# A change to a kernel

A Trainium2 kernel in Tile for eight cores. Each change is traced through the code before it is run; then its result is given, and at the end why.

## The inputs

From the reference program:

~~~python
kernel_name = 'mk_hybrid_d1_jaxref_r8_44caf8'
~~~

The reference program's inputs, by name, type and shape, before any split over the cores:

~~~text
L0_attn_a_x: bfloat16 [4, 256, 256]
L0_attn_a_wq: bfloat16 [256, 3072]
L0_attn_a_wkv_a: bfloat16 [256, 128]
L0_attn_a_wkv_b: bfloat16 [64, 4096]
L0_attn_a_wo: bfloat16 [2048, 256]
L0_attn_a_kv_norm_w: bfloat16 [64]
L0_attn_b_Wq: bfloat16 [256, 256]
L0_attn_b_Wk: bfloat16 [256, 256]
L0_attn_b_Wv: bfloat16 [256, 256]
L0_attn_b_Wo: bfloat16 [256, 256]
L0_ffn_gate_w: bfloat16 [60, 256]
L0_ffn_shared_gate_w: bfloat16 [1, 256]
L0_ffn_w13: bfloat16 [60, 352, 256]
L0_ffn_w2: bfloat16 [60, 256, 176]
L0_ffn_se_gate_up_w: bfloat16 [1408, 256]
L0_ffn_se_down_w: bfloat16 [256, 704]
~~~

## The kernel

This version passes the check below.

~~~python
import numpy as np
import ml_dtypes
import concourse.bass as bass
from concourse import mybir
from concourse.libnrt import TRN2_NUM_CORES_PER_NODE
from concourse.replica_groups import get_cc_xor_peer_info
BF = mybir.dt.bfloat16
F32 = mybir.dt.float32
F16 = mybir.dt.float16
I32 = mybir.dt.int32
ALU = mybir.AluOpType
ACT = mybir.ActivationFunctionType
AX = mybir.AxisListType
RG = [list(range(8))]
NEG = -1.0e30
PADV = -1.0e35
CAP = 28
SL = CAP // 2
SR = 8 * SL
NV = 64
EMPTY = (44, 60)
def input_shard_spec():
    return {
        "L0_attn_a_x": (("core_a", "core_b"), None, None),
    }
def _tables():
    bf = ml_dtypes.bfloat16
    t = np.arange(256, dtype=np.float64)
    def cs(dim):
        inv = 1.0 / 10000.0 ** (np.arange(0, dim, 2, dtype=np.float64) / dim)
        f = np.outer(t, inv)
        emb = np.concatenate([f, f], -1)
        c, s = np.cos(emb), np.sin(emb)
        s[:, : dim // 2] *= -1.0
        return c, s
    c64, s64 = cs(64)
    c16, s16 = cs(16)
    tab = np.concatenate([c64, s64], -1)
    tabT = np.concatenate([np.tile(c16.T, (8, 1)), np.tile(s16.T, (8, 1))], -1)
    tabT = np.concatenate([tabT, tabT * 16.0 ** -0.5], -1)
    q = np.arange(256)[:, None]
    k = np.arange(256)[None, :]
    mask = np.where(k <= q, 0.0, NEG)
    return tab.astype(np.float16), tabT.astype(np.float16), mask.astype(bf)
def kernel(tc, ins, outs):
    nc = tc.nc
    tab_np, tabT_np, mask_np = _tables()
    tabT_d = nc.inline_tensor(tabT_np, name="rope_tab_t")
    tab_d = nc.inline_tensor(tab_np, name="rope_tab")
    mask_d = nc.inline_tensor(mask_np, name="cmask")
    ins = {k: v[tuple(slice(None) for _ in v.shape)] for k, v in ins.items()}
    x_d = ins["L0_attn_a_x"]
    V, S, G, PE = nc.vector, nc.scalar, nc.gpsimd, nc.tensor
    ORDERED = {mybir.EngineType.PE, mybir.EngineType.DVE, mybir.EngineType.Activation}
    SC = 192.0 ** -0.5
    with tc.sbuf_pool(name="const", bufs=1) as cp, tc.sbuf_pool(name="work", bufs=2) as wp, \
            tc.psum_pool(name="ps", bufs=8) as pp, tc.tile_pool(name="dr", bufs=1, space=bass.MemoryType.DRAM) as dp:
        def ps(shape, dt=F32):
            return pp.tile(shape, dt, name="ps", tag="ps")
        flip = [0]
        def evac(out, in_, eng=None, scale=None):
            if eng is None:
                eng = "v" if flip[0] % 2 == 0 else "s"
                flip[0] += 1
            if eng == "v":
                if scale is None:
                    V.tensor_copy(out, in_)
                else:
                    V.tensor_scalar(out, in_, scale, None, ALU.mult)
            else:
                S.activation(out, in_, ACT.Copy, scale=1.0 if scale is None else scale)
        xk = cp.tile([128, 2, 256], BF, name="xk")
        nc.sync.dma_start(out=xk[:], in_=x_d[0].rearrange("(t p) d -> p t d", p=128))
        wkb = cp.tile([128, 8, 128], BF, name="wkb")
        wvz = cp.tile([128, 16, 128], BF, name="wvz")
        wkvb_v = ins["L0_attn_a_wkv_b"].rearrange("l (j two c) -> l j two c", two=2, c=256)
        wkva = cp.tile([128, 2, 128], BF, name="wkva")
        nc.sync.dma_start(out=wkva[:], in_=ins["L0_attn_a_wkv_a"].rearrange("(k p) c -> p k c", p=128))
        wq = cp.tile([128, 2, 3072], BF, name="wq")
        wq_v = ins["L0_attn_a_wq"].rearrange("(k p) c -> p k c", p=128)
        nc.sync.dma_start(out=wq[:, :, 0:768], in_=wq_v[:, :, 0:768])
        nc.sync.dma_start(out=wq[:, :, 768:1536], in_=wq_v[:, :, 768:1536])
        tabk = cp.tile([128, 2, 128], F16, name="tabk")
        nc.sync.dma_start(out=tabk[:], in_=tab_d[:, 0:128].rearrange("(t p) c -> p t c", p=128))
        nw = cp.tile([128, 64], BF, name="nw")
        nc.sync.dma_start(out=nw[:], in_=ins["L0_attn_a_kv_norm_w"].partition_broadcast(128))
        for par in range(2):
            nc.sync.dma_start(out=wkb[par * 64:par * 64 + 64], in_=wkvb_v[:, :, par, 0:128])
        for i in range(2, 4):
            nc.sync.dma_start(out=wq[:, :, i * 768:(i + 1) * 768], in_=wq_v[:, :, i * 768:(i + 1) * 768])
        pid = nc.sync.partition_id()
        half = nc.sync.snap(pid % 2)
        est = nc.s_assert_within(nc.sync.snap(pid * 8 - ((pid + 1) // 8) * 4), 0, 52)
        half_v = nc.vector.snap(nc.vector.partition_id() % 2)
        own = bass.ds(half * 128, 128)
        other = bass.ds(nc.s_assert_within(nc.sync.snap(128 - half * 128), 0, 128), 128)
        mask = cp.tile([128, 256], BF, name="mask")
        nc.sync.dma_start(out=mask[:], in_=mask_d[own, :])
        wvz_v = wvz[:].rearrange("p (j two) c -> p j two c", two=2)
        G.memset(wvz_v[0:64, :, 1, :], 0.0)
        G.memset(wvz_v[64:128, :, 0, :], 0.0)
        for par in range(2):
            nc.sync.dma_start(out=wvz_v[par * 64:par * 64 + 64, :, par, :], in_=wkvb_v[:, :, par, 128:256])
        xo = cp.tile([128, 256], BF, name="xo")
        nc.sync.dma_start(out=xo[:], in_=x_d[0, own, :])
        wo = cp.tile([128, 16, 256], BF, name="wo")
        nc.sync.dma_start(out=wo[:], in_=ins["L0_attn_a_wo"].rearrange("(h p) c -> p h c", p=128))
        gwn = cp.tile([65, 256], BF, name="gwn")
        V.memset(gwn[32:64], 0.0)
        gw_d = ins["L0_ffn_gate_w"]
        gw_v = gw_d[0:56, :].rearrange("(S g j) d -> g S j d", g=4, j=2)
        for g in range(4):
            n = 7 if g < 2 else 6
            nc.sync.dma_start(out=gwn[16 * g:16 * g + 2 * n], in_=gw_v[g, 0:n])
            nc.sync.dma_start(out=gwn[16 * g + 14:16 * g + 16], in_=gw_d[52 + 2 * g:54 + 2 * g, :])
        nc.sync.dma_start(out=gwn[64:65], in_=ins["L0_ffn_shared_gate_w"][:, :])
        sdn = cp.tile([128, 2, 704], BF, name="sdn")
        nc.sync.dma_start(out=sdn[:], in_=ins["L0_ffn_se_down_w"].rearrange("(k p) i -> p k i", p=128))
        w13T = cp.tile([128, 2, 2816], BF, name="w13T")
        w2A = cp.tile([128, 1, 2048], BF, name="w2A")
        w2B = cp.tile([128, 1, 2048], BF, name="w2B")
        seT = cp.tile([128, 2, 1408], BF, name="seT")
        sdT = cp.tile([128, 6, 256], BF, name="sdT")
        wbT = cp.tile([128, 2, 4, 256], BF, name="wbT")
        nc.sync.dma_start_transpose(out=w13T[:], in_=ins["L0_ffn_w13"].rearrange("e i d -> (e i) d")[bass.ds(est * 352, 2816)])
        nc.sync.dma_start_transpose(out=seT[:], in_=ins["L0_ffn_se_gate_up_w"])
        w2_v = ins["L0_ffn_w2"].rearrange("e h i -> (e h) i")
        nc.sync.dma_start_transpose(out=w2A[:], in_=w2_v[bass.ds(est * 256, 2048), 0:128])
        nc.sync.dma_start_transpose(out=w2B[:], in_=w2_v[bass.ds(est * 256, 2048), 48:176])
        wbn = cp.tile([128, 4, 2, 256], BF, name="wbn")
        for i, n in enumerate(("Wq", "Wk", "Wv", "Wo")):
            nc.sync.dma_start(out=wbn[:, i], in_=ins["L0_attn_b_" + n].rearrange("(k p) c -> p k c", p=128))
        tbk = cp.tile([128, 2, 256], F16, name="tbk")
        tbk_v = tabT_d[:, 0:512].rearrange("p (a t) -> p a t", a=2)
        maskb = cp.tile([128, 256], BF, name="maskb")
        for i, rows in enumerate((own, other)):
            nc.sync.dma_start(out=tbk[:, :, i * 128:i * 128 + 128], in_=tbk_v[:, :, rows])
            nc.sync.dma_start(out=maskb[:, i * 128:i * 128 + 128], in_=mask_d[own, rows])
        tbq = cp.tile([128, 2, 128], F16, name="tbq")
        nc.sync.dma_start(out=tbq[:], in_=tabT_d[:, 512:1024].rearrange("p (a t) -> p a t", a=2)[:, :, own])
        ident = cp.tile([128, 128], BF, name="ident")
        identh = cp.tile([128, 128], F16, name="identh")
        identf = cp.tile([128, 128], F32, name="identf")
        dz = cp.tile([128, 512], BF, name="dz")
        V.memset(dz[:], 0.0)
        with tc.high_priority():
            G.memset(identf[:], 0.0)
            G.affine_select(out=identf[:], in_=identf[:], compare_op=ALU.not_equal, fill=1.0, base=0,
                            pattern=[[-1, 128]], channel_multiplier=1)
        def keep_warm(n):
            t = ps([128, 512])
            for _ in range(n):
                PE.matmul(t[:], dz[:, 0:128], dz[:], start=True, stop=True)
        def rstd(var_ap, scale, eps, n, tag):
            r = wp.tile([128, n], F32, name="rstd" + tag, tag="rstd" + tag)
            assert scale == 1.0
            V.tensor_scalar(r[:], var_ap, eps, None, ALU.add)
            G.tensor_tensor(r[:], r[:], mhalf[:, 0:n], ALU.pow)
            return r
        def layernorm(outs_, ins_, tag):
            n = len(ins_)
            st = [wp.tile([128, 6], F32, name="lnst" + tag) for _ in range(n)]
            mv = [wp.tile([128, 2], F32, name="lnmv" + tag) for _ in range(n)]
            r = []
            for i, a in enumerate(ins_):
                V.bn_stats(st[i][:], a)
                V.bn_aggr(mv[i][:], st[i][:])
                r.append(rstd(mv[i][:, 1:2], 1.0, 1e-5, 1, "ln" + tag))
            for i, (o, a) in enumerate(zip(outs_, ins_)):
                V.tensor_scalar(o, a, mv[i][:, 0:1], r[i][:], ALU.subtract, ALU.mult)
        mhalf = cp.tile([128, 2], F32, name="mhalf")
        kcat = cp.tile([128, 2, 130], BF, name="kcat")
        with tc.high_priority():
            G.memset(mhalf[:], -0.5)
            G.memset(kcat[:, :, 128:129], 1.0)
        def rms_factor(kvc):
            ss = wp.tile([128, 2], F32, name="ss")
            junk = wp.tile([128, 2, 64], F32, name="junk")
            for t in range(2):
                S.activation(junk[:, t], kvc[:, t, 0:64], ACT.Square, scale=0.125, accum_out=ss[:, t:t + 1])
            V.tensor_scalar(ss[:], ss[:], 1e-6, None, ALU.add)
            rk = wp.tile([128, 2], F32, name="rk")
            return rk, G.tensor_tensor(rk[:], ss[:], mhalf[:], ALU.pow)
        xn = cp.tile([128, 2, 256], F16, name="xn")
        xnT = cp.tile([128, 2, 2, 128], F16, name="xnT")
        xoT = cp.tile([128, 2, 128], F16, name="xoT")
        wkbT = cp.tile([128, 1024], BF, name="wkbT")
        kT = cp.tile([128, 256], BF, name="kT")
        qn = cp.tile([128, 16, 128], BF, name="qn")
        qcat = cp.tile([128, 16, 128], BF, name="qcat")
        qcT = cp.tile([128, 16, 128], BF, name="qcT")
        wq_h = wq[:].rearrange("p k (h c) -> p k h c", c=192)
        def q_nope(g):
            t = ps([128, 4, 128])
            for i in range(4):
                h = 4 * g + i
                for k in range(2):
                    PE.matmul(t[:, i], wq_h[:, k, h, 0:128], xoT[:, k], start=(k == 0), stop=(k == 1))
            evac(qn[:, 4 * g:4 * g + 4], t[:], "s", scale=SC)
        def q_rope(g):
            t = ps([128, 8, 64])
            for k in range(2):
                PE.matmul(t[:], xoT[:, k], wq_h[:, k, 8 * g:8 * g + 8, 128:192], start=(k == 0), stop=(k == 1))
            qr = wp.tile([128, 8, 64], BF, name="qr")
            evac(qr[:], t[:], "s", scale=SC)
            return qr
        def rope_q(g, qr):
            r1 = wp.tile([128, 8, 64], BF, name="r1")
            r2 = wp.tile([128, 8, 64], BF, name="r2")
            V.tensor_tensor(r1[:], qr[:], tabk[:, bass.ds(half_v, 1), 0:64].to_broadcast([128, 8, 64]), ALU.mult)
            V.tensor_tensor(r2[:, :, 0:32], qr[:, :, 32:64], tabk[:, bass.ds(half_v, 1), 64:96].to_broadcast([128, 8, 32]), ALU.mult)
            V.tensor_tensor(r2[:, :, 32:64], qr[:, :, 0:32], tabk[:, bass.ds(half_v, 1), 96:128].to_broadcast([128, 8, 32]), ALU.mult)
            V.tensor_tensor(qcat[:, 8 * g:8 * g + 8, 0:64], r1[:], r2[:], ALU.add)
        def q_lat(g):
            t = ps([128, 8, 64])
            for i in range(8):
                h = 8 * g + i
                PE.matmul(t[:, i], qn[:, h], wkbT[:, h * 64:(h + 1) * 64], start=True, stop=True)
            evac(qcat[:, 8 * g:8 * g + 8, 64:128], t[:], "s")
        def q_tr(g):
            t = ps([128, 8, 128], BF)
            for i in range(8):
                PE.transpose(t[:, i], qcat[:, 8 * g + i], ident[:])
            evac(qcT[:, 8 * g:8 * g + 8], t[:], "v")
        front = tc.manual_schedule(engines=ORDERED)
        front.__enter__()
        keep_warm(9)
        V.tensor_copy(ident[:], identf[:])
        V.tensor_copy(identh[:], identf[:])
        layernorm([xn[:, 0], xn[:, 1]], [xk[:, 0], xk[:, 1]], "a")
        t = ps([128, 2, 2, 128], F16)
        for i in range(2):
            for k in range(2):
                PE.transpose(t[:, k, i, :], xn[:, i, k * 128:(k + 1) * 128], identh[:])
        S.activation(xnT[:], t[:], ACT.Copy)
        V.tensor_copy(xoT[:], t[:, :, bass.ds(half_v, 1), :].rearrange("p k a t -> p k (a t)"))
        kvc = ps([128, 2, 128])
        for t in range(2):
            for k in range(2):
                PE.matmul(kvc[:, t], xnT[:, k, t], wkva[:, k], start=(k == 0), stop=(k == 1))
        def wkb_tr(u):
            t = ps([128, 512], BF)
            for j in range(4):
                PE.transpose(t[:, j * 128:(j + 1) * 128], wkb[:, 4 * u + j], ident[:])
            evac(wkbT[:, u * 512:u * 512 + 512], t[:], "vs"[u])
        kr1 = wp.tile([128, 2, 64], F32, name="kr1")
        kr2 = wp.tile([128, 2, 64], F32, name="kr2")
        V.tensor_tensor(kr1[:], kvc[:, :, 64:128], tabk[:, :, 0:64], ALU.mult)
        V.tensor_tensor(kr2[:, :, 0:32], kvc[:, :, 96:128], tabk[:, :, 64:96], ALU.mult)
        V.tensor_tensor(kr2[:, :, 32:64], kvc[:, :, 64:96], tabk[:, :, 96:128], ALU.mult)
        V.tensor_tensor(kcat[:, :, 0:64], kr1[:], kr2[:], ALU.add)
        qr0 = q_rope(0)
        q_nope(0)
        rope_q(0, qr0)
        q_nope(1)
        rk, rk_ins = rms_factor(kvc)
        wkb_tr(0)
        for t in range(2):
            V.scalar_tensor_tensor(kcat[:, t, 64:128], kvc[:, t, 0:64], rk[:, t:t + 1], nw[:], ALU.mult, ALU.mult)
        q_lat(0)
        qr1 = q_rope(1)
        t = ps([128, 256], BF)
        for i in range(2):
            PE.transpose(t[:, i * 128:(i + 1) * 128], kcat[:, i, 0:128], ident[:])
        evac(kT[:], t[:], "v")
        rope_q(1, qr1)
        wkb_tr(1)
        q_nope(2)
        q_tr(0)
        q_nope(3)
        front.__exit__(None, None, None)
        pool_late = tc.issue_after(rk_ins.ins)
        pool_late.__enter__()
        hsel = cp.tile([128, 8, 128], BF, name="hsel")
        G.memset(hsel[:], 1.0)
        G.affine_select(out=hsel[:], in_=hsel[:], compare_op=ALU.is_ge, fill=0.0, base=0, pattern=[[-16, 8], [0, 128]], channel_multiplier=1)
        G.affine_select(out=hsel[:], in_=hsel[:], compare_op=ALU.is_ge, fill=0.0, base=15, pattern=[[16, 8], [0, 128]], channel_multiplier=-1)
        hcol = cp.tile([128, 8], F32, name="hcol")
        G.tensor_copy(hcol[:], hsel[:, :, 0])
        gwT = cp.tile([128, 2, 65], F32, name="gwT")
        negj = cp.tile([128, 128], BF, name="negj")
        G.memset(negj[:], -1.0 / 256)
        w13C = cp.tile([128, 2, 8, 128], BF, name="w13C")
        G.memset(w13C[:, :, :, 0:16], 0.0)
        G.memset(sdT[0:64, 5], 0.0)
        hC = [cp.tile([128, 2, SR], BF, name=f"hC{i}") for i in range(4)]
        for h in hC:
            G.memset(h[0:64], 0.0)
        ones = cp.tile([128, 128], F16, name="ones")
        G.memset(ones[:], 1.0)
        upper = cp.tile([128, 128], F16, name="upper")
        G.affine_select(out=upper[:], in_=ones[:], compare_op=ALU.is_ge, fill=0.0, base=0,
                        pattern=[[1, 128]], channel_multiplier=-1)
        slot1 = cp.tile([128, CAP, 16], F16, name="slot1")
        G.iota(slot1[:], pattern=[[1, CAP], [0, 16]], base=1, channel_multiplier=0, allow_small_or_imprecise_dtypes=True)
        XP = 4 * CAP
        xs = [cp.tile([128, 8, XP + 2 * (i == 3)], F16, name=f"xs{i}") for i in range(4)]
        xr = [cp.tile([128, 8, XP + 2 * (i == 3)], F16, name=f"xr{i}") for i in range(4)]
        PCS = ((0, 4), (4, 6), (6, 7), (7, 8))
        ys = [cp.tile([128, b - a, 2, 256], BF, name=f"ys{i}") for i, (a, b) in enumerate(PCS)]
        yr = [cp.tile([128, b - a, 2, 256], BF, name=f"yr{i}") for i, (a, b) in enumerate(PCS)]
        G.memset(xs[3][:, :, XP:XP + 2], 0.0)
        pad = cp.tile([128, 65], BF, name="pad")
        G.memset(pad[:], 0.0)
        for e in EMPTY:
            G.memset(pad[:, e:e + 2], -2 * PADV)
        pool_late.__exit__(None, None, None)
        def prep_w(u):
            o = 16 * (1 - u)
            G.tensor_copy(w13C[:, :, :, 64 * u + o:64 * u + 64],
                          w13T[:].rearrange("p k (e i) -> p k e i", e=8)[:, :, :, 288 - 176 * u + o:352 - 176 * u])
        wsT = cp.tile([128, 2, 2, 16, 2, 8], BF, name="wsT")
        def prep_wb(i):
            t = ps([128, 2, 256], BF)
            for k in range(2):
                for oo in range(2):
                    PE.transpose(t[:, k, oo * 128:(oo + 1) * 128], wbn[:, i, oo, k * 128:(k + 1) * 128], ident[:])
            evac(wbT[:, :, i, :], t[:], "v" if i == 0 else "s")
        def prep_ws():
            for i in range(2):
                for a in range(2):
                    G.tensor_copy(wsT[:, :, i, :, a, :], wbT[:, :, i, :].rearrange("p k (h a d) -> p k h a d", a=2, d=8)[:, :, :, 1 - a, :])
        def prep_sd(c0):
            t = ps([128, 3, 256], BF)
            for c in range(3):
                o = min(576, (c0 + c) * 128)
                for k in range(2):
                    PE.transpose(t[:, c, k * 128:k * 128 + 128], sdn[:, k, o:o + 128], ident[:])
            if c0 == 0:
                evac(sdT[:, 0:3], t[:], "v")
            else:
                evac(sdT[:, 3:5], t[:, 0:2], "s")
                evac(sdT[64:128, 5], t[64:128, 2], "s")
        gb = cp.tile([128, 2, 65], BF, name="gb")
        def prep(i):
            if i == 1:
                t = ps([128, 2, 65])
                for k in range(2):
                    PE.matmul(t[:, k], ident[:], gb[:, k], start=True, stop=False)
                    for a in range(2):
                        PE.matmul(t[:, k], negj[:], gb[:, a], start=False, stop=(a == 1))
                S.activation(gwT[:], t[:], ACT.Copy)
                return
            t = ps([128, 2, 66], BF)
            for k in range(2):
                PE.transpose(t[:, k, 0:65], gwn[:, k * 128:(k + 1) * 128], ident[0:65, 0:65])
            S.activation(gb[:], t[:, :, 0:65], ACT.Copy)
            t = ps([128, 2, 128], BF)
            for k in range(2):
                PE.transpose(t[:, k], xo[:, k * 128:(k + 1) * 128], ident[:])
            S.activation(xrT[:], t[:], ACT.Copy)
        xrT = cp.tile([128, 2, 128], BF, name="xrT")
        def scores(lhs, rhs, nmx, h0, mask, between):
            att = wp.tile([128, 2, 256], F16, name="att", bufs=5)
            s = ps([128, 2, 256])
            PE.matmul(s[:], ident[:], mask[:].unsqueeze(1).to_broadcast([128, 2, 256]), start=True, stop=True, skip_group_check=True)
            for i in range(2):
                PE.matmul(s[:, i], lhs(h0 + i), rhs(h0 + i), start=False, stop=True, skip_group_check=True)
            between(h0 // 2)
            V.tensor_reduce(nmx[:, h0:h0 + 2], s[:], AX.X, ALU.max, negate=True)
            for i in range(2):
                S.activation(att[:, i], s[:, i], ACT.Exp, bias=nmx[:, h0 + i:h0 + i + 1])
            return att
        def transposed(att, eng):
            attT = wp.tile([128, 4, 128], F16, name="attT", bufs=4)
            t = ps([128, 4, 128], F16)
            for i in range(2):
                for kt in range(2):
                    PE.transpose(t[:, 2 * i + kt], att[:, i, kt * 128:(kt + 1) * 128], identh[:])
            evac(attT[:], t[:], eng)
            return attT
        def attention(lhs, rhs, nmx, mask, av, fin, evac_by, extra, mid):
            att, attT = {}, {}
            tr_at = (3, 4, 5, 6, 7, 8, 8, 9)
            def between(i):
                mid(i)
                if i == 2 and evac_by[0] == "s":
                    attT[0] = transposed(att.pop(0), evac_by[0])
            av_at = (4, 5, 6, 7, 8, 9, 9, 10)
            for i in range(11 + len(fin)):
                for pr in range(8):
                    if tr_at[pr] == i and evac_by[pr] == "s" and pr > 0:
                        attT[pr] = transposed(att.pop(pr), evac_by[pr])
                if i < 8:
                    att[i] = scores(lhs, rhs, nmx, 2 * i, mask, between)
                for pr in range(8):
                    if tr_at[pr] == i and evac_by[pr] == "v":
                        attT[pr] = transposed(att.pop(pr), evac_by[pr])
                for pr in range(8):
                    if av_at[pr] == i:
                        av(pr, attT.pop(pr))
                for n, f in enumerate(fin):
                    for pr in range(8):
                        if av_at[pr] + 1 + n == i:
                            f(pr)
                extra(i)
        nmxa = cp.tile([128, 16], F32, name="nmxa")
        yT = cp.tile([128, 16, 128], BF, name="yT")
        ya = {}
        def av_a(pr, attT):
            if pr % 2 == 0:
                ya[pr // 2] = ps([128, 4, 65])
            y = ya[pr // 2]
            for i in range(2):
                for kt in range(2):
                    PE.matmul(y[:, 2 * (pr % 2) + i], attT[:, 2 * i + kt], kcat[:, kt, 64:129],
                              start=(kt == 0), stop=(kt == 1))
        yn_, ylT_ = {}, {}
        oa = []
        def fin_a1(pr):
            if pr % 2 == 0:
                return
            y = ya.pop(pr // 2)
            rs = wp.tile([128, 4, 1], F32, name="rsA")
            V.reciprocal(rs[:], y[:, :, 64:65])
            yn = yn_[pr] = wp.tile([128, 4, 64], BF, name="yn")
            V.tensor_tensor(yn[:], y[:, :, 0:64], rs[:].to_broadcast([128, 4, 64]), ALU.mult)
        def fin_a2(pr):
            if pr % 2 == 0:
                return
            yn = yn_.pop(pr)
            t = ps([128, 2, 128], BF)
            for j in range(2):
                PE.transpose(t[:, j], yn[:, 2 * j:2 * j + 2, :].rearrange("p a b -> p (a b)"), ident[:])
            ylT = ylT_[pr] = wp.tile([128, 2, 128], BF, name="ylT")
            evac(ylT[:], t[:], "v" if pr >= 5 else "s")
        def wo_start():
            oa.extend(ps([128, 128])[:] for _ in range(2))
            for k in range(2):
                PE.matmul(oa[k], ident[:], xrT[:, k], start=True, stop=False)
            wo_heads(0)
        def wo_heads(g):
            for k in range(2):
                for h in range(4 * g, 4 * g + 4):
                    PE.matmul(oa[k], wo[:, h, k * 128:(k + 1) * 128], yT[:, h], start=False, stop=(h == 15))
        def fin_a3(pr):
            if pr % 2 == 0:
                return
            g = pr // 2
            ylT = ylT_.pop(pr)
            n = 2 if pr == 7 else 4
            for a in range(0, 4, n):
                t = ps([128, n, 128])
                for i in range(n):
                    PE.matmul(t[:, i], wvz[:, 4 * g + a + i], ylT[:, (a + i) // 2], start=True, stop=True)
                evac(yT[:, 4 * g + a:4 * g + a + n], t[:], "v" if a == 2 else "s")
            if pr >= 5:
                wo_heads(pr // 2 - 1)
        def fin_a4(pr):
            if pr == 7:
                wo_heads(3)
        def extra_a(i):
            if i == 1:
                q_tr(1)
            if i in (7, 9):
                prep((i - 7) // 2)
            if i == 8:
                prep_sd(0)
            if i == 11:
                wo_start()
            if i in (8, 9):
                prep_w(i - 8)
        front = tc.manual_schedule(engines=ORDERED)
        front.__enter__()
        attention(lambda h: qcT[:, h], lambda h: kT[:], nmxa, mask, av_a, [fin_a1, fin_a2, fin_a3, fin_a4], "vvsvvvsv",
                  extra_a, lambda i: q_lat(1) if i == 0 else None)
        x1T = cp.tile([128, 2, 128], F32, name="x1T")
        S.activation(x1T[:, 0], oa[0], ACT.Copy)
        V.tensor_copy(x1T[:, 1], oa[1])
        prep_wb(0)
        front.__exit__(None, None, None)
        cnt = [cp.tile([128, 1], F32, name=f"cnt{i}") for i in range(2)]
        def ffn(xTf, xout, which, rounds=1):
            order = tc.manual_schedule(engines=ORDERED)
            order.__enter__()
            lg = ps([128, 65])
            PE.matmul(lg[:], negj[:], pad[:], start=True, stop=False)
            xp = ps([128, 2, 128])
            for k in range(2):
                PE.transpose(xp[:, k], xTf[:, k], identf[:])
            for k in range(2):
                PE.matmul(lg[:], xTf[:, k], gwT[:, k], start=False, stop=(k == 1))
            lp = lg[:, 0:NV]
            xpf = xp[:].rearrange("p k d -> p (k d)")
            if which == 0:
                prep_wb(1)
                prep_sd(3)
            else:
                keep_warm(3)
            st = wp.tile([128, 6], F32, name="st")
            V.bn_stats(st[:], xpf)
            m8 = wp.tile([128, 8], F32, name="m8")
            V.max(m8[:], lp)
            mv = wp.tile([128, 2], F32, name="mv")
            V.bn_aggr(mv[:], st[:])
            V.memset(m8[:, 4:8], PADV)
            r_ = rstd(mv[:, 1:2], 1.0, 1e-5, 1, "f")
            lr = wp.tile([128, NV], F32, name="lr")
            V.match_replace(out=lr[:], in_to_replace=m8[:], in_values=lp, imm_value=PADV)
            xm = wp.tile([128, 256], F32, name="xm")
            sel = wp.tile([128, NV], F16, name="sel")
            V.tensor_tensor(sel[:], lr[:], lp, ALU.not_equal)
            nmean = wp.tile([128, 1], F32, name="nmean")
            V.tensor_scalar(nmean[:], mv[:, 0:1], -1.0, None, ALU.mult)
            S.activation(xm[:], xpf, ACT.Identity, bias=nmean[:])
            cum = ps([128, 2, NV])
            PE.matmul(cum[:, 0], upper[:], sel[:], start=True, stop=True)
            PE.matmul(cum[:, 1], ones[:], sel[:], start=True, stop=True)
            keep_warm(3)
            pos = wp.tile([128, NV], F16, name="pos")
            V.tensor_tensor(pos[:], cum[:, 0], sel[:], ALU.mult)
            xh = wp.tile([128, 256], F16, name="xh")
            S.activation(xh[:], xm[:], ACT.Copy, scale=r_[:])
            nr = wp.tile([128, 1], F32, name="nr")
            G.tensor_scalar(nr[:], r_[:], -1.0, None, ALU.mult)
            nm = wp.tile([128, 1], F32, name="nm")
            nm_ins = G.tensor_tensor(nm[:], m8[:, 0:1], nr[:], ALU.mult)
            if which == 0:
                with tc.issue_after(nm_ins.ins):
                    prep_ws()
            el = wp.tile([128, NV], F32, name="el")
            sm = wp.tile([128, 2], F32, name="sm")
            S.activation(sm[:, 1:2], lg[:, 64:65], ACT.Exp, scale=nr[:])
            S.activation(el[:], lp, ACT.Exp, bias=nm[:], scale=r_[:], accum_out=sm[:, 0:1])
            xin = wp.tile([128, 256], F32, name="xin")
            acc = ps([128, 256])
            for r in range(rounds):
                if r > 0:
                    V.tensor_scalar(pos[:], pos[:], -float(CAP), None, ALU.add)
                P = cp.tile([128, 4, CAP, 16], F16, name="P", tag="qn")
                def place(g):
                    V.tensor_tensor(P[:, g], pos[:, 16 * g:16 * g + 16].unsqueeze(1).to_broadcast([128, CAP, 16]), slot1[:], ALU.is_equal)
                place(0)
                place(1)
                if r == 0:
                    xT = wp.tile([128, 2, 128], F16, name="xT")
                    t = ps([128, 2, 128], F16)
                    for k in range(2):
                        PE.transpose(t[:, k], xh[:, k * 128:(k + 1) * 128], identh[:])
                    S.activation(xT[:], t[:], ACT.Copy)
                for g in range(4):
                    Pv = P[:, g].rearrange("p s (S j) -> p S j s", S=8)
                    for k in range(2):
                        t = ps([128, 8, 2, CAP])
                        PE.matmul(t[:], xh[:, k * 128:(k + 1) * 128], Pv, start=True, stop=True)
                        evac(xs[g][:, :, k * 2 * CAP:(k + 1) * 2 * CAP].rearrange("p S (j s) -> p S j s", j=2), t[:], "vs"[k])
                    if g < 2:
                        place(g + 2)
                    if r == 0 and g == 2:
                        if which is not None:
                            V.tensor_reduce(cnt[which][:], cum[:, 1], AX.X, ALU.max)
                        if which == 1:
                            V.tensor_tensor(xs[3][:, :, XP + 1:XP + 2], cnt[0][:].unsqueeze(1).to_broadcast([128, 8, 1]),
                                            cnt[1][:].unsqueeze(1).to_broadcast([128, 8, 1]), ALU.max)
                with tc.collective(replica_groups=RG, shared_outs=[x[:] for x in xr], sems=4) as cc:
                    inc = [cc.remote_dma_broadcast_einops(xr[g][:], xs[g][:], remote_sem=cc.sems[g], rearrange="R p S f -> S p R f")
                           for g in range(4)]
                    for g in range(4):
                        cc.wait_inc(cc.sems[g], inc[g], acquire=[xr[g][:]])
                if r == 0:
                    warm = wp.tile([128, 1], F32, name="warm")
                    S.activation(warm[:], xT[:, 0, 0:1], ACT.Silu)
                    V.tensor_scalar(sm[:, 1:2], sm[:, 1:2], 1.0, None, ALU.add)
                    V.reciprocal(sm[:], sm[:])
                    cw = wp.tile([128, NV], F16, name="cw")
                    V.scalar_tensor_tensor(cw[:], el[:], sm[:, 0:1], sel[:], ALU.mult, ALU.mult)
                    hs = wp.tile([128, 6, 128], BF, name="hs", bufs=1)
                    for c0 in (0, 3):
                        gu = [ps([128, 3, 128]) for _ in range(2)]
                        for u in range(2):
                            for c in range(3):
                                o = u * 704 + min(576, (c0 + c) * 128)
                                for k in range(2):
                                    PE.matmul(gu[u][:, c], seT[:, k, o:o + 128], xT[:, k], start=(k == 0), stop=(k == 1))
                        sl = wp.tile([128, 512], F32, name="sl", bufs=3)
                        S.activation(sl[:, 0:384], gu[0][:].rearrange("p a b -> p (a b)"), ACT.Silu)
                        V.tensor_tensor(hs[:, c0:c0 + 3].rearrange("p a b -> p (a b)"), gu[1][:].rearrange("p a b -> p (a b)"), sl[:, 0:384], ALU.mult)
                    S.activation(xin[:], xpf, ACT.Copy)
                def shared_down():
                    sa = ps([128, 256])
                    for c in range(6):
                        PE.matmul(sa[:], hs[:, c], sdT[:, c], start=(c == 0), stop=(c == 5))
                    xres = wp.tile([128, 256], F32, name="xres")
                    V.scalar_tensor_tensor(xres[:], sa[:], sm[:, 1:2], xin[:], ALU.mult, ALU.add)
                    return xres
                Pc = cp.tile([128, 8, 2, 8, SL], F16, name="Pc", tag="qcat")
                PT = cp.tile([128, 16, 128], F16, name="PT", tag="qcT")
                for g in range(4):
                    for q in range(2):
                        G.tensor_tensor(
                            Pc[:, 2 * g:2 * g + 2, q].rearrange("p j R l -> p l R j"), P[:, g].rearrange("p (q l) (R j) -> p q l R j", q=2, R=8)[:, q],
                            cw[:, 16 * g:16 * g + 16].rearrange("p (R j) -> p R j", R=8).unsqueeze(1).to_broadcast([128, SL, 8, 2]), ALU.mult)
                def flip_p(h):
                    t = ps([128, 8, 128], F16)
                    for j in range(4):
                        for q in range(2):
                            PE.transpose(t[0:SR, 2 * j + q], Pc[:, 4 * h + j, q].rearrange("p R l -> p (R l)"), identh[:])
                    evac(PT[0:SR, 8 * h:8 * h + 8], t[0:SR], "v")
                def up_proj(j):
                    xv = xr[j // 2][:, :, 0:XP].rearrange("p R (k j q l) -> p k j q R l", k=2, j=2, q=2)
                    gp, up = ps([128, 2, 2 * SR]), ps([128, 2 * SR])
                    for o, w in ((gp[:, 0], w13T[:, :, j * 352:j * 352 + 128]), (gp[:, 1], w13C[:, :, j]), (up[:], w13T[:, :, j * 352 + 176:j * 352 + 304])):
                        for k in range(2):
                            PE.matmul(o, w[:, k], xv[:, k, j % 2], start=(k == 0), stop=(k == 1))
                    sl = wp.tile([128, 2, 2 * SR], F32, name="sle", tag="sl", bufs=3)
                    S.activation(sl[:, 0], gp[:, 0], ACT.Silu)
                    S.activation(sl[64:128, 1], gp[64:128, 1], ACT.Silu)
                    ht = wp.tile([128, 2, SR], BF, name="ht", bufs=4)
                    V.tensor_tensor(ht[:].rearrange("p q s -> p (q s)"), up[:], sl[:, 0], ALU.mult)
                    V.tensor_tensor(hC[j % 4][64:128].rearrange("p q s -> p (q s)"), gp[0:64, 1], sl[64:128, 1], ALU.mult)
                    return ht
                def down_proj(j, ht):
                    yp = [ps([128, 256])[:] for _ in range(2)] if j == 7 else ps([128, 2, 256])
                    yq = yp if j == 7 else [yp[:, q] for q in range(2)]
                    i = [i for i, (a, b) in enumerate(PCS) if a <= j < b][0]
                    for q in range(2):
                        PE.matmul(yq[q][0:SR], ht[:, q], w2A[:, 0, j * 256:(j + 1) * 256], start=True, stop=False)
                        PE.matmul(yq[q][0:SR], hC[j % 4][:, q], w2B[:, 0, j * 256:(j + 1) * 256], start=False, stop=True)
                        if j == 7:
                            evac(ys[i][0:SR, 0, q], yq[q][0:SR], "sv"[q])
                    if j < 7:
                        evac(ys[i][0:SR, j - PCS[i][0]], yp[0:SR], "s")
                hts = {}
                for j in range(8 + 2):
                    if j < 8:
                        hts[j] = up_proj(j)
                    if j == 1 and r == 0:
                        xres = shared_down()
                    if j >= 2:
                        down_proj(j - 2, hts.pop(j - 2))
                    if j in (3, 6):
                        flip_p(j // 3 - 1)
                    if j == 7 and r == 0 and xout is out_1:
                        PE.matmul(acc[:], identf[:], xres[:], start=True, stop=False)
                with tc.collective(replica_groups=RG, shared_outs=[y[0:SR] for y in yr], sems=4) as cc:
                    inc = [cc.remote_dma_broadcast_einops(yr[i][0:SR].rearrange("p j q d -> p (j q d)"), ys[i][0:SR].rearrange("p j q d -> p (j q d)"),
                                                          remote_sem=cc.sems[i], rearrange="R (S p) f -> S (R p) f") for i in range(4)]
                    for i in range(4):
                        cc.wait_inc(cc.sems[i], inc[i], acquire=[yr[i][0:SR]])
                for i, (a, b) in enumerate(PCS):
                    for j in range(a, b):
                        for q in range(2):
                            PE.matmul(acc[:], PT[0:SR, 2 * j + q], yr[i][0:SR, j - a, q], start=(xout is out_2 and r + j + q == 0), stop=(r == rounds - 1 and j == 7 and q == 1))
            if which == 0:
                prep_wb(2)
                prep_wb(3)
            if xout is out_1:
                keep_warm(5)
            order.__exit__(None, None, None)
            xout(acc, xres)
        x2 = cp.tile([128, 256], F32, name="x2")
        x2T = cp.tile([128, 2, 128], F32, name="x2T")
        x3T = cp.tile([128, 2, 128], F32, name="x3T")
        xb = cp.tile([128, 256], F16, name="xb")
        x4 = cp.tile([128, 256], BF, name="x4")
        def out_1(acc, xres):
            st = wp.tile([128, 6], F32, name="st")
            V.bn_stats(st[:], acc[:])
            mv = wp.tile([128, 2], F32, name="mv")
            V.bn_aggr(mv[:], st[:])
            r = rstd(mv[:, 1:2], 1.0, 1e-5, 1, "f")
            xm = wp.tile([128, 256], F32, name="xm")
            V.tensor_scalar(xm[:], acc[:], mv[:, 0:1], None, ALU.subtract)
            V.tensor_scalar(xb[:], xm[:], r[:], None, ALU.mult)
            S.activation(x2[:], acc[:], ACT.Copy)
        def out_2(acc, xres):
            V.tensor_tensor(x4[:], acc[:], xres[:], ALU.add)
        evb = cp.tile([128, 8, 2, 128], F16, name="evb")
        pbT = cp.tile([128, 2, 128], F16, name="pbT")
        def swap(xbT):
            with tc.collective(replica_groups=RG, shared_outs=[pbT[:]], sems=1, stream="pair") as cc:
                for arm in tc.SwitchCoreId([mybir.EngineType.Pool], n=TRN2_NUM_CORES_PER_NODE):
                    peer = get_cc_xor_peer_info(arm.logical, 1, node_id_4=arm.node_id_4)
                    cc.remote_dma(pbT[:], xbT[:], remote_sem=cc.sems[0], pid=peer.peer_pid, routing_id=peer.peer_routing_id,
                                  dma_engine_mask=peer.peer_dma_mask)
                cc.wait_inc(cc.sems[0], bin(peer.peer_dma_mask).count("1"), acquire=[pbT[:]])
        def swap_all(xbT):
            with tc.collective(replica_groups=RG, shared_outs=[evb[:]], sems=1) as cc:
                i0 = cc.remote_dma_broadcast_einops(evb[:], xbT[:], remote_sem=cc.sems[0], repeat="R p k t -> S p R k t")
                cc.wait_inc(cc.sems[0], i0, acquire=[evb[:]])
            pid_v = nc.vector.partition_id()
            peer = nc.s_assert_within(nc.vector.snap(pid_v + 1 - (pid_v % 2) * 2), 0, 7)
            V.tensor_copy(pbT[:], evb[:, bass.ds(peer, 1)].rearrange("p R k t -> p (R k) t"))
        def stage_b(swap):
            xbT = cp.tile([128, 2, 128], F16, name="xbT")
            t = ps([128, 2, 128], F16)
            for k in range(2):
                PE.transpose(t[:, k], xb[:, k * 128:(k + 1) * 128], identh[:])
            evac(xbT[:], t[:], "v")
            swap(xbT)
            def rope_t(out, o, tab):
                m, n = out.shape[1:]
                b1 = wp.tile([128, m, n], BF, name=f"b1_{m}_{n}")
                b2 = wp.tile([128, m, n], BF, name=f"b2_{m}_{n}")
                for a, b in ((0, b1), (1, b2)):
                    V.tensor_tensor(b[:], o[a], tab[:, a].unsqueeze(1).to_broadcast([128, m, n]), ALU.mult)
                V.tensor_tensor(out, b1[:], b2[:], ALU.add)
            wsv = wsT[:].rearrange("p k w h a d -> p k w (h a d)")
            def rows(which, x, o):
                for a, w in ((0, wbT), (1, wsv)):
                    for c in range(2):
                        for k in range(2):
                            PE.matmul(o[a][:, c], w[:, k, which, c * 128:(c + 1) * 128], x[:, k], start=(k == 0), stop=(k == 1))
                return o
            def keys(o, c, i, x):
                for a, w in ((0, wbT), (1, wsv)):
                    for k in range(2):
                        PE.matmul(o[a][:, i * 128:i * 128 + 128], w[:, k, 1, c * 128:(c + 1) * 128], x[:, k], start=(k == 0), stop=(k == 1))
            def values(i, x):
                t = ps([128, 256])
                for k in range(2):
                    PE.matmul(t[:], x[:, k], wbT[:, k, 2, :], start=(k == 0), stop=(k == 1))
                S.activation(vb[:, i, :, 0:16], t[:].rearrange("p (h d) -> p h d", d=16), ACT.Copy)
            order = tc.manual_schedule(engines=ORDERED)
            order.__enter__()
            warm = wp.tile([128, 1], F32, name="warm")
            S.activation(warm[:], xbT[:, 0, 0:1], ACT.Exp)
            qbT = cp.tile([128, 2, 128], BF, name="qbT")
            o = rows(0, xbT, [ps([128, 2, 128]) for _ in range(2)])
            rope_t(qbT[:], [t[:] for t in o], tbq)
            qm = cp.tile([128, 16, 128], BF, name="qm")
            for h in range(2):
                S.activation(qm[:, h], qbT[:, 0], ACT.Copy, scale=hcol[:, h:h + 1])
            for h, n in ((2, 2), (4, 4), (8, 4), (12, 4)):
                G.tensor_tensor(qm[:, h:h + n], qbT[:, h // 8].unsqueeze(1).to_broadcast([128, n, 128]), hsel[:, h % 8:h % 8 + n], ALU.mult)
            vb = cp.tile([128, 2, 16, 17], BF, name="vb")
            with tc.high_priority():
                G.memset(vb[:, :, :, 16:17], 1.0)
            kbT = cp.tile([128, 2, 256], BF, name="kbT")
            kp = [[ps([128, 256]) for _ in range(2)] for _ in range(2)]
            for c in range(2):
                keys(kp[c], c, 0, xbT)
            rope_t(kbT[:, 0:1, 0:128], [t[:, 0:128].unsqueeze(1) for t in kp[0]], tbk[:, :, 0:128])
            values(0, xbT)
            for c in range(2):
                keys(kp[c], c, 1, pbT)
            rope_t(kbT[:, 0:1, 128:256], [t[:, 128:256].unsqueeze(1) for t in kp[0]], tbk[:, :, 128:256])
            values(1, pbT)
            t = ps([128, 2, 128])
            for k in range(2):
                PE.transpose(t[:, k], x2[:, k * 128:(k + 1) * 128], identf[:])
            S.activation(x2T[:], t[:], ACT.Copy)
            nmxb = cp.tile([128, 16], F32, name="nmxb")
            ob, xo3 = [], []
            on = [cp.tile([128, 8, 16], BF, name=f"on{c}") for c in range(2)]
            onT = cp.tile([128, 2, 128], BF, name="onT")
            def av_b(pr, attT):
                if pr % 4 == 0:
                    ob.append(ps([128, 8, 17]))
                for i in range(2):
                    for kt in range(2):
                        PE.matmul(ob[pr // 4][:, 2 * (pr % 4) + i], attT[:, 2 * i + kt], vb[:, kt, 2 * pr + i], start=(kt == 0), stop=(kt == 1))
            def fin_b1(pr):
                c = pr // 4
                if pr % 4 == 3:
                    rb = wp.tile([128, 8, 1], F32, name="rb")
                    V.reciprocal(rb[:], ob[c][:, :, 16:17])
                    V.tensor_tensor(on[c][:], ob[c][:, :, 0:16], rb[:].to_broadcast([128, 8, 16]), ALU.mult)
            def fin_b2(pr):
                c = pr // 4
                if pr % 4 == 3:
                    t = ps([128, 128], BF)
                    PE.transpose(t[:], on[c][:].rearrange("p h d -> p (h d)"), ident[:])
                    V.tensor_copy(onT[:, c], t[:])
            def fin_b3(pr):
                c = pr // 4
                if pr % 4 == 3:
                    for d in range(2):
                        if c == 0:
                            xo3.append(ps([128, 128]))
                            PE.matmul(xo3[d][:], identf[:], x2T[:, d], start=True, stop=False)
                        PE.matmul(xo3[d][:], wbT[:, c, 3, d * 128:(d + 1) * 128], onT[:, c], start=False, stop=(c == 1))
            def warm_b(i):
                if i == 2:
                    rope_t(kbT[:, 1:2], [t[:].unsqueeze(1) for t in kp[1]], tbk)
                if i >= 12:
                    keep_warm(2 if i == 12 else 1)
            attention(lambda h: qm[:, h], lambda h: kbT[:, h // 8], nmxb, maskb, av_b, [fin_b1, fin_b2, fin_b3], "svsvvvsv", warm_b, lambda i: None)
            order.__exit__(None, None, None)
            S.activation(x3T[:, 0], xo3[0][:], ACT.Copy)
            V.tensor_copy(x3T[:, 1], xo3[1][:])
        ffn(x1T, out_1, 0)
        stage_b(swap)
        ffn(x3T, out_2, 1)
        evo = cp.tile([128, 8, 256], BF, name="evo")
        def store():
            with tc.collective(replica_groups=RG, shared_outs=[evo[:]], sems=4) as cc:
                inc = [cc.remote_dma_broadcast_einops(evo[h * 32:h * 32 + 32], x4[h * 32:h * 32 + 32], remote_sem=cc.sems[h], repeat="R p f -> S p R f")
                       for h in range(4)]
                for h in range(4):
                    cc.wait_inc(cc.sems[h], inc[h], acquire=[evo[h * 32:h * 32 + 32]])
            out_v = outs[0].rearrange("b (t p) d -> p (b t) d", p=128)
            for h in range(4):
                nc.sync.dma_start(out=out_v[h * 32:h * 32 + 32], in_=evo[h * 32:h * 32 + 32])
        most = cp.tile([128, 1], I32, name="most")
        V.tensor_reduce(most[:], xr[3][:, :, XP + 1], AX.X, ALU.max)
        load = nc.values_load(most[0:1, 0:1], min_val=0, max_val=128)
        store()
        with tc.If(load > CAP):
            ffn(x1T, out_1, None, -(-128 // CAP))
            stage_b(swap_all)
            ffn(x3T, out_2, None, -(-128 // CAP))
            store()
~~~

## The check

Each version is built for the chip and then run in the instruction-level simulator with its race detector on. The run must end, and the outputs must be finite and agree with the reference within bounds. A version can fail by a data race, a semaphore race, a deadlock, NaN or inf, wrong values, a read of memory that it has not written, or a refusal by the build. The simulator fills memory that was never written with NaN and refuses most reads of bytes that still belong to an earlier tile. Tile gives a tile its slot at its first write; tiles of one tag take their slots in the order in which the code first writes them, while other ready work may be reordered; a deadlock over slots is found when the kernel is built.

## Change 1, to the kernel above

~~~diff
--- before.py
+++ after.py
@@ -105,15 +105,9 @@
         nc.sync.dma_start(out=xo[:], in_=x_d[0, own, :])
         wo = cp.tile([128, 16, 256], BF, name="wo")
         nc.sync.dma_start(out=wo[:], in_=ins["L0_attn_a_wo"].rearrange("(h p) c -> p h c", p=128))
-        gwn = cp.tile([65, 256], BF, name="gwn")
-        V.memset(gwn[32:64], 0.0)
-        gw_d = ins["L0_ffn_gate_w"]
-        gw_v = gw_d[0:56, :].rearrange("(S g j) d -> g S j d", g=4, j=2)
-        for g in range(4):
-            n = 7 if g < 2 else 6
-            nc.sync.dma_start(out=gwn[16 * g:16 * g + 2 * n], in_=gw_v[g, 0:n])
-            nc.sync.dma_start(out=gwn[16 * g + 14:16 * g + 16], in_=gw_d[52 + 2 * g:54 + 2 * g, :])
-        nc.sync.dma_start(out=gwn[64:65], in_=ins["L0_ffn_shared_gate_w"][:, :])
+        gwn = cp.tile([61, 256], BF, name="gwn")
+        nc.sync.dma_start(out=gwn[0:60], in_=ins["L0_ffn_gate_w"][:, :])
+        nc.sync.dma_start(out=gwn[60:61], in_=ins["L0_ffn_shared_gate_w"][:, :])
         sdn = cp.tile([128, 2, 704], BF, name="sdn")
         nc.sync.dma_start(out=sdn[:], in_=ins["L0_ffn_se_down_w"].rearrange("(k p) i -> p k i", p=128))
         w13T = cp.tile([128, 2, 2816], BF, name="w13T")
@@ -277,6 +271,11 @@
         G.affine_select(out=hsel[:], in_=hsel[:], compare_op=ALU.is_ge, fill=0.0, base=15, pattern=[[16, 8], [0, 128]], channel_multiplier=-1)
         hcol = cp.tile([128, 8], F32, name="hcol")
         G.tensor_copy(hcol[:], hsel[:, :, 0])
+        perm = cp.tile([61, 65], BF, name="perm")
+        perm_v = perm[:, 0:64].rearrange("e (g S j) -> e g S j", g=4, j=2)
+        G.tensor_copy(perm_v[:, :, 0:7], ident[0:61, 0:56].rearrange("e (S g j) -> e g S j", g=4, j=2))
+        G.tensor_copy(perm_v[:, :, 7], ident[0:61, 52:60].rearrange("e (g j) -> e g j", j=2))
+        G.tensor_copy(perm[:, 64:65], ident[0:61, 60:61])
         gwT = cp.tile([128, 2, 65], F32, name="gwT")
         negj = cp.tile([128, 128], BF, name="negj")
         G.memset(negj[:], -1.0 / 256)
@@ -341,10 +340,10 @@
                         PE.matmul(t[:, k], negj[:], gb[:, a], start=False, stop=(a == 1))
                 S.activation(gwT[:], t[:], ACT.Copy)
                 return
-            t = ps([128, 2, 66], BF)
-            for k in range(2):
-                PE.transpose(t[:, k, 0:65], gwn[:, k * 128:(k + 1) * 128], ident[0:65, 0:65])
-            S.activation(gb[:], t[:, :, 0:65], ACT.Copy)
+            t = ps([128, 2, 65])
+            for k in range(2):
+                PE.matmul(t[:, k], gwn[:, k * 128:(k + 1) * 128], perm[:], start=True, stop=True)
+            S.activation(gb[:], t[:], ACT.Copy)
             t = ps([128, 2, 128], BF)
             for k in range(2):
                 PE.transpose(t[:, k], xo[:, k * 128:(k + 1) * 128], ident[:])
@@ -585,11 +584,9 @@
                     return xres
                 Pc = cp.tile([128, 8, 2, 8, SL], F16, name="Pc", tag="qcat")
                 PT = cp.tile([128, 16, 128], F16, name="PT", tag="qcT")
-                for g in range(4):
-                    for q in range(2):
-                        G.tensor_tensor(
-                            Pc[:, 2 * g:2 * g + 2, q].rearrange("p j R l -> p l R j"), P[:, g].rearrange("p (q l) (R j) -> p q l R j", q=2, R=8)[:, q],
-                            cw[:, 16 * g:16 * g + 16].rearrange("p (R j) -> p R j", R=8).unsqueeze(1).to_broadcast([128, SL, 8, 2]), ALU.mult)
+                def weigh(g):
+                    V.tensor_tensor(Pc[:, 2 * g:2 * g + 2].rearrange("p j q R l -> p q l R j"), P[:, g].rearrange("p (q l) (R j) -> p q l R j", q=2, j=2),
+                                    cw[:, 16 * g:16 * g + 16].rearrange("p (R j) -> p R j", j=2).unsqueeze(1).unsqueeze(1).to_broadcast([128, 2, SL, 8, 2]), ALU.mult)
                 def flip_p(h):
                     t = ps([128, 8, 128], F16)
                     for j in range(4):
@@ -624,6 +621,8 @@
                 for j in range(8 + 2):
                     if j < 8:
                         hts[j] = up_proj(j)
+                    if j in (1, 2, 4, 5):
+                        weigh(j - 1 - j // 4)
                     if j == 1 and r == 0:
                         xres = shared_down()
                     if j >= 2:
~~~

### Trace

1. The diff, in order:
   - `gwn` shrinks from `[65, 256]` to `[61, 256]`. The row-permuting DMAs and `V.memset(gwn[32:64], 0.0)` go; two plain DMAs fill rows 0:60 and 60:61.
   - A new tile `perm` `[61, 65]` BF in pool `const` is written by three Pool copies from `ident`, inside `pool_late`.
   - `prep(0)` swaps two BF transposes for two matmuls into `ps([128, 2, 65])` F32; `gb` is copied from it.
   - The eight Pool multiplies into `Pc` (tag `qcat`) become `weigh(g)`, four multiplies on VectorE.
   - `weigh` is called in the expert loop at j = 1, 2, 4, 5.

2. Is every row of `gwn` written? The old slices end at `gw_d[58:60]`, so the gate has 60 rows. The new DMAs write 0:60 and the shared gate in 60:61, which is all 61 partitions. The removed memset covered only rows of the old 16-per-group layout, and nothing now reads beyond row 60. No unwritten byte remains.

3. Is `perm` complete, and are its shapes right? `perm_v` is `[61, 4, 8, 2]`.
   - The first copy covers S = 0..6. The source `ident[0:61, 0:56]` viewed as `e g S j` is `[61, 4, 7, 2]`, equal to the destination.
   - The second copy writes S = 7 as `[61, 4, 2]` from columns 52:60.
   - The third writes column 64 from ident column 60.

   All 65 columns are written. The copies are SBUF to SBUF on Pool, with three free dims at most. `ident` is written by `V.tensor_copy(ident[:], identf[:])` early in `front`, before this code, so Tile sees the read after the write.

4. Does the permutation agree with the old rows? Column 16g + 2S + j takes expert 8S + 2g + j for S < 7.
   - First: g=0, S=0, j=0 gives column 0, expert 0.
   - Middle: g=1, S=3, j=1 gives column 23, expert 27, as before.
   - Last: g=3, S=7, j=1 gives column 63, expert 52+6+1 = 59, as before.
   - A difference: g=2, S=6 gives columns 44 and 45 experts 52 and 53, and g=3, S=6 gives columns 60 and 61 experts 54 and 55. The old code held zeros there.

5. Do these duplicates get selected? `EMPTY = (44, 60)` sets pad columns 44:46 and 60:62 to `-2 * PADV`. `PE.matmul(lg[:], negj[:], pad[:], start=True, stop=False)` gives 128 × (−1/256) × 2e35, about −1e35. An ordinary logit added to this in fp32 is far below one unit in the last place (near 1e28), so the result is the same as with zeros. The duplicates stay masked; the suspicion closes on the pad line.

6. The new matmuls in `prep(0)`: lhsT is `gwn` `[61, 128]`, rhs is `perm` `[61, 65]`, out is `[128, 65]`. Both k parts take 2 × 65 × 4 = 520 bytes in one bank. The second `start=True` clears bits but not data, as the Trainium skill's PSUM page states, and the first group is already finished. Each output is one bf16 value times 1.0 plus zeros, so `gb` receives it exactly. `S.activation(gb[:], t[:], ACT.Copy)` has equal shapes.

7. Can PE wait on `perm` for ever? `perm` on Pool follows `rk_ins`, which belongs to `front`, already traced. `prep(0)` runs at `i == 7` of the later attention. The dependencies run forward only, so there is no cycle.

8. Does `weigh` come before its readers? j=1 gives g=0, j=2 gives 1, j=4 gives 4−1−1 = 2, j=5 gives 3. `flip_p(0)` at j=3 reads experts 0..3, written by g 0 and 1. `flip_p(1)` at j=6 reads 4..7, written by g 2 and 3. `cw` is written on VectorE earlier in the first round, and `P` by `place` on VectorE. In later rounds the next `P` and `Pc` need earlier reads finished, all earlier in the written order. No cycle arises over tags `qn` and `qcat`.

9. Are the index maps equal? Old: slot q·14 + l, expert 2R + j of group g, goes to `Pc[2g+j, q, R, l]`. The new rearrangement uses j=2, hence R=8, and the same places. `cw` broadcast to `[128, 2, 14, 8, 2]` matches. Values would be equal.

10. Is the new operand encodable? The output is `Pc[:, 2 * g:2 * g + 2].rearrange("p j q R l -> p q l R j")`. Row strides within `Pc` are: expert 2·8·14 = 224, q 112, R 14, l 1. In the iterated order the free dims are:
    - q [112, 2]
    - l [1, 14]
    - R [14, 8]
    - j [224, 2]

    Merging neighbours needs an outer step equal to inner step × inner count. For q over l, 112 against 14: no. For l over R, 1 against 112: no. For R over j, 14 against 448: no. Four free dims remain.

11. The other operands: `P[:, g]` in order q, l, R, j has steps 224, 16, 2, 1 and is contiguous, so it collapses. `cw` is zero-step dims of 2 and 14 over a contiguous 16. Only the destination needs four.

12. What does the engine take? The Trainium skill's page on DVE scalar operands names `s3s3d3_tt` as three 3-D patterns with no immediate, which fits a two-tensor op: two sources and one destination of three dims. The SBUF page says the partition extent is carried apart, as an active-channel count, so the three are free dims. The old call had l, R, j: exactly three, with q peeled into a Python loop. That agrees with the limit, whereas the new call folds q back in. Another printed instruction, the `wsT` copy, also loops `i` and `a` and leaves k, h, d. The step with four irreducible dims therefore does not fit the form. Whether the builder splits such a call is not printed.

13. Weighing. The gate rewrite closes by the pad line and by full coverage of `perm`. The order and indexing of `weigh` close by the loop numbers. The open fault is the four-dimensional destination of the VectorE multiply, which is fixed at build time on any schedule and so comes before any run. The forecast is a refusal by the build; the remaining doubt is whether the two-tensor form here admits a fourth free dim.

Verdict before the run: the build refuses it (chance of passing: 40 in 100).

### Result

The version passed the check.

## Why change 1 passed

A near version was refused by the build:

~~~text
AssertionError: matmul: the stationary operand (lhsT) lowers to [[1792, 128], [28, 8], [1, 14]], which must be a [K, M] pattern with exactly one free dimension (got 3 dims including the partition dim); slice or rearrange lhsT so its free dims merge (the compiler back end: "RHS AP can only have one free dimension")
~~~

From that version to this one:

~~~diff
--- before.py
+++ after.py
@@ -583,14 +583,14 @@
                     V.scalar_tensor_tensor(xres[:], sa[:], sm[:, 1:2], xin[:], ALU.mult, ALU.add)
                     return xres
-                Pc = cp.tile([128, 8, 8, CAP], F16, name="Pc", tag="qcat")
+                Pc = cp.tile([128, 8, 2, 8, SL], F16, name="Pc", tag="qcat")
                 PT = cp.tile([128, 16, 128], F16, name="PT", tag="qcT")
                 def weigh(g):
-                    V.tensor_tensor(Pc[:, 2 * g:2 * g + 2].rearrange("p j R s -> p s R j"), P[:, g].rearrange("p s (R j) -> p s R j", j=2),
-                                    cw[:, 16 * g:16 * g + 16].rearrange("p (R j) -> p R j", j=2).unsqueeze(1).to_broadcast([128, CAP, 8, 2]), ALU.mult)
+                    V.tensor_tensor(Pc[:, 2 * g:2 * g + 2].rearrange("p j q R l -> p q l R j"), P[:, g].rearrange("p (q l) (R j) -> p q l R j", q=2, j=2),
+                                    cw[:, 16 * g:16 * g + 16].rearrange("p (R j) -> p R j", j=2).unsqueeze(1).unsqueeze(1).to_broadcast([128, 2, SL, 8, 2]), ALU.mult)
                 def flip_p(h):
                     t = ps([128, 8, 128], F16)
                     for j in range(4):
                         for q in range(2):
-                            PE.transpose(t[0:SR, 2 * j + q], Pc[:, 4 * h + j, :, q * SL:(q + 1) * SL], identh[:])
+                            PE.transpose(t[0:SR, 2 * j + q], Pc[:, 4 * h + j, q].rearrange("p R l -> p (R l)"), identh[:])
                     evac(PT[0:SR, 8 * h:8 * h + 8], t[0:SR], "v")
                 def up_proj(j):
~~~

The near version kept `Pc` as `[128, 8, 8, CAP]` and handed `Pc[:, 4 * h + j, :, q * SL:(q + 1) * SL]` to `PE.transpose` as stationary operand. R steps 28 and l runs 14 of 28, so the two free dims cannot merge, and the build refused `[[1792, 128], [28, 8], [1, 14]]`.

This version stores q outside R: `Pc = cp.tile([128, 8, 2, 8, SL], F16, name="Pc", tag="qcat")`. Then `Pc[:, 4 * h + j, q].rearrange("p R l -> p (R l)")` has R step 14 over l count 14, one run of 112. The deciding rule, one free dimension for lhsT, comes from the message.

The cost is a `weigh` destination with four unmerged free dims: [112, 2], [1, 14], [14, 8], [224, 2]. The build accepted it; how it was lowered is not shown.

The rest holds by printed lines. `perm` fills all 65 columns, and the duplicated experts in columns 44:46 and 60:62 are masked by `G.memset(pad[:, e:e + 2], -2 * PADV)`. `weigh` at j = 1, 2 precedes `flip_p(0)` at j = 3, and at j = 4, 5 precedes `flip_p(1)` at j = 6. `weigh` puts each value at the place the old Pool loop gave it.

On a chip. No chip run of this version is shown, and a pass in the simulator leaves that open.

The trace in hindsight. Step 12 went wrong: "The step with four irreducible dims therefore does not fit the form." Step 10's strides are right, but step 12 assumed that every two-tensor multiply must use `s3s3d3_tt`. The skill page calls that layout "three 3-D patterns", and the SBUF page speaks of the ISA's 4-D tensor layout. The printed code gave no evidence either way: `PE.matmul(o, w[:, k], xv[:, k, j % 2], ...)` reads `xv` as q, R, l with three free dims, so it settles nothing for four on VectorE; the step had no printed refusal to lean on, and the old q loop was read as proof of a limit.

The place no step visited is the stationary operand of `PE.transpose(t[0:SR, 2 * j + q], ...)`, where the near version did fail. Step 13 repeated the error: it called the four-dimensional destination "the open fault", which it is not, and forecast a refusal from it, though it left some doubt that the form admits a fourth free dim.

To carry over. When a change re-lays a tile that feeds `PE.transpose` or a matmul's lhsT, check that the stationary slice merges to one free dim. Do not read a limit for an elementwise operand out of one named instruction layout.
